# A change to a kernel

A Trainium2 kernel in raw Bass for eight cores. Each change is traced through the code before it is run; then its result is given, and at the end why.

## The inputs

From the reference program:

~~~python
kernel_name = 'mk_adaln_d1_jaxref_1024_43c8be'
def setup_inputs(seed: int = 0):
    np.random.seed(seed)
    _w = jnp.asarray
    def _L0_attn_setup():
        import jax, jax.numpy as jnp
        import numpy as np
        D_MODEL, N_HEADS, N_KV, HEAD_DIM, D_LAT = (1024, 8, 2, 128, 32)
        N_REP = N_HEADS // N_KV
        B, T = (2, 2048)
        key = jax.random.key(seed)
        ks = jax.random.split(key, 8)
        s = lambda fan_in: 1.0 / np.sqrt(fan_in)
        return {'x': jax.random.normal(ks[0], (B, T, D_MODEL), jnp.float32), 'wq': jax.random.normal(ks[1], (D_MODEL, N_HEADS * HEAD_DIM), jnp.float32) * s(D_MODEL), 'wk_down': jax.random.normal(ks[2], (D_MODEL, N_KV * D_LAT), jnp.float32) * s(D_MODEL), 'wv_down': jax.random.normal(ks[3], (D_MODEL, N_KV * D_LAT), jnp.float32) * s(D_MODEL), 'wk_up': jax.random.normal(ks[4], (D_LAT, HEAD_DIM), jnp.float32) * s(D_LAT), 'wv_up': jax.random.normal(ks[5], (D_LAT, HEAD_DIM), jnp.float32) * s(D_LAT), 'wo': jax.random.normal(ks[6], (N_HEADS * HEAD_DIM, D_MODEL), jnp.float32) * s(N_HEADS * HEAD_DIM)}
    _L0_attn_in = _L0_attn_setup()
    def _L0_ffn_setup():
        import jax, jax.numpy as jnp
        import numpy as np
        TOP_K = 2
        key = jax.random.key(seed)
        ks = jax.random.split(key, 8)
        B, T, D, H, E = (2, 2048, 1024, 512, 8)
        s = 1.0 / np.sqrt(D)
        return {'x': jax.random.normal(ks[0], (B, T, D), dtype=jnp.float32), 'W_g': jax.random.normal(ks[1], (D, E), dtype=jnp.float32) * s, 'W_gate': jax.random.normal(ks[2], (E, D, H), dtype=jnp.float32) * s, 'W_up': jax.random.normal(ks[3], (E, D, H), dtype=jnp.float32) * s, 'W_down': jax.random.normal(ks[4], (E, H, D), dtype=jnp.float32) * (1.0 / np.sqrt(H)), 'W_shared_gate': jax.random.normal(ks[5], (D, H), dtype=jnp.float32) * s, 'W_shared_up': jax.random.normal(ks[6], (D, H), dtype=jnp.float32) * s, 'W_shared_down': jax.random.normal(ks[7], (H, D), dtype=jnp.float32) * (1.0 / np.sqrt(H))}
    _L0_ffn_in = _L0_ffn_setup()
    _L0_c = _w((lambda *s: np.random.randn(*s).astype(np.float32) * 0.05)(8, 1024))
    _L0_wmod = _w((lambda *s: np.random.randn(*s).astype(np.float32) * 0.05)(1024, 6 * 1024) * (1024 ** -0.5))
    _d = {
        "L0_attn_x": _L0_attn_in["x"],
        "L0_attn_wq": _L0_attn_in["wq"],
        "L0_attn_wk_down": _L0_attn_in["wk_down"],
        "L0_attn_wv_down": _L0_attn_in["wv_down"],
        "L0_attn_wk_up": _L0_attn_in["wk_up"],
        "L0_attn_wv_up": _L0_attn_in["wv_up"],
        "L0_attn_wo": _L0_attn_in["wo"],
        "L0_ffn_W_g": _L0_ffn_in["W_g"],
        "L0_ffn_W_gate": _L0_ffn_in["W_gate"],
        "L0_ffn_W_up": _L0_ffn_in["W_up"],
        "L0_ffn_W_down": _L0_ffn_in["W_down"],
        "L0_ffn_W_shared_gate": _L0_ffn_in["W_shared_gate"],
        "L0_ffn_W_shared_up": _L0_ffn_in["W_shared_up"],
        "L0_ffn_W_shared_down": _L0_ffn_in["W_shared_down"],
        "L0_c": _L0_c,
        "L0_wmod": _L0_wmod,
    }
    _x0 = _d["L0_attn_x"]
    _d["L0_attn_x"] = jax.random.normal(jax.random.fold_in(jax.random.key(seed), 1), (8, 2048, 1024), dtype=_x0.dtype)
    del _x0
    return _d
~~~

## The kernel

This version passes the check below. Parts that the changes do not touch are left out, as marked.

~~~python
import numpy as np
import ml_dtypes
from contextlib import ExitStack
import concourse.bass as bass
import concourse.mybir as mybir
from concourse.bass_utils import run_bass_kernel_spmd
F32 = mybir.dt.float32
BF16 = mybir.dt.bfloat16
AX = mybir.AxisListType.X
ALU = mybir.AluOpType
ACT = mybir.ActivationFunctionType
T = 2048
# ... lines 13 to 28 left out
UNITS = [(c, p, j) for c in range(4) for p in range(4) for j in range(4 * c + 4)]
UNO = {u: n for n, u in enumerate(UNITS)}
NU = len(UNITS)
def units_to(c):
    return sum(4 * (4 * b + 4) for b in range(c))
def unit_span(u):
    c, p, j = UNITS[u]
# ... lines 36 to 87 left out
def attention(c):
    s = []
    for u in range(units_to(c), units_to(c + 1)):
        s.append(("u", u))
        for back in (3,):
            v = u - back
            if v >= 0 and UNITS[v][2] == 4 * UNITS[v][0] + 3:
                s.append(("nz", UNITS[v][0], UNITS[v][1]))
# ... lines 96 to 162 left out
def schedule():
# ... lines 164 to 194 left out
    s += [("pv", NU - 2), ("pv", NU - 1), ("nz", 3, 3), ("tail", 0), ("xt", 0)]
# ... lines 196 to 217 left out
        if x[0] in ("u", "tail"):
            new = 1 if x[0] == "u" else 2
            if new != phase:
                phase, n = new, 0
        if x[0] in ("wup", "wqt", "wqf", "mc", "mr", "wo", "tr", "kn", "qn", "out", "xr", "rt") or (x[0] == "pj" and x[3] == 0):
            at[x] = rings[phase][n % len(rings[phase])]
            n += 1
            if x[0] == "pj":
                for k in range(1, 4):
                    at[x[:3] + (k,)] = at[x]
    return at
def build_program():
    nc = bass.Bass("TRN2", target_bir_lowering=False, dynamic_dma_scratch_size=8192)
    dx = nc.dram_tensor("x", [T, D], F32, kind="ExternalInput")
    dwq = nc.dram_tensor("wq", [D, D], F32, kind="ExternalInput")
    dwkd = nc.dram_tensor("wk_down", [D, 64], F32, kind="ExternalInput")
    dwvd = nc.dram_tensor("wv_down", [D, 64], F32, kind="ExternalInput")
    dwku = nc.dram_tensor("wk_up", [LAT, 128], F32, kind="ExternalInput")
    dwvu = nc.dram_tensor("wv_up", [LAT, 128], F32, kind="ExternalInput")
    dwo = nc.dram_tensor("wo", [D, D], F32, kind="ExternalInput")
    dwg = nc.dram_tensor("w_g", [D, E], F32, kind="ExternalInput")
    dwgate = nc.dram_tensor("w_gate", [E, D, HE], F32, kind="ExternalInput")
    dwup = nc.dram_tensor("w_up", [E, D, HE], F32, kind="ExternalInput")
    dwdown = nc.dram_tensor("w_down", [E, HE, D], F32, kind="ExternalInput")
    dwsg = nc.dram_tensor("w_sg", [D, HE], F32, kind="ExternalInput")
    dwsu = nc.dram_tensor("w_su", [D, HE], F32, kind="ExternalInput")
    dwsd = nc.dram_tensor("w_sd", [HE, D], F32, kind="ExternalInput")
    dc_in = nc.dram_tensor("c_row", [D], F32, kind="ExternalInput")
    dwmod = nc.dram_tensor("wmod", [D, 6 * D], F32, kind="ExternalInput")
    d_h2 = nc.dram_tensor("h2_rows", [T, D], BF16, kind="Internal")
    dy = nc.dram_tensor("y", [T + 128, D], F32, kind="ExternalOutput")
    bf = ml_dtypes.bfloat16
    ii, jj = np.indices((128, 128))
    ob_np = np.zeros((128, 5, 8), np.float32)
    for p in range(4):
        ob_np[0:32, p, p] = 1.0
        ob_np[64:96, p, 4 + p] = 1.0
    ob_np[0:32, 4, 0:4] = 1.0
# ... lines 256 to 262 stand in the diff
    d_tri = nc.inline_tensor((ii < jj).astype(np.float32).astype(bf), name="c_tri")
    lane = np.arange(128, dtype=np.float32)
    minus = np.where((lane == 32) | (lane == 96), -1.0, 0.0)
    d_lane = nc.inline_tensor(np.stack([lane, T + lane, -(T + lane), -0.5 + 0 * lane, minus, 1e-30 + 0 * lane], 1)
                              .astype(np.float32), name="c_lane")
    ctx = ExitStack()
    with ctx:
        def sb(name, shape, dt):
            return nc.alloc_sbuf_tensor(name, shape, dt)
        def sem(name):
            return ctx.enter_context(nc.semaphore(name))
        base, _top = nc.bump_sbuf(220800)
        def at(name, shape, dt, off):
            return nc.alloc_sbuf_tensor_at(name, shape, dt, offset=base + off)
        w_q = [at("w_q%d" % q, [128, 7 * SLOT_ELEMS + 4 * HE], BF16, 4096 * q) for q in range(6)]
        def w_of(k, e):
            o = SLOT_ELEMS * phys(e) + HE * (k % 4)
            return w_q[k // 4][:, o:o + HE]
        def w_region(r):
            o = SLOT_ELEMS * (r // 6)
            return w_q[r % 6][:, o:o + 4 * HE]
        def every_fourth(rows, dc):
            o = 512 * (dc // 4)
            return rows[:, o:o + 512].rearrange("p (a u) -> p u a", u=4)[:, dc % 4, :]
        def low(name, shape, dt, page, off=0):
            return at(name, shape, dt, 4096 * (LOW + page) + off)
        def high(name, shape, dt, page, off=0):
            return at(name, shape, dt, 4096 * (UPP + PLACE.get(page, page)) + off)
        wm = low("wm", [128, 8, D], F32, 0)
        xr = low("xr", [128, NXR, D], F32, 8)
        hT = low("hT", [128, 8, 2 * D], BF16, 16)
        q_aug = high("q_aug", [128, 2, 2 * D], BF16, 0)
        k_aug = high("k_aug", [128, T], BF16, 2)
        va = high("va", [128, 16, 64], BF16, 3)
        ones32 = high("ones32", [128, 128], F32, 3, 2048)
        wupT = high("wupT", [128, 2, 32], BF16, 3, 2560)
        k2 = high("k2", [128, 512], BF16, 3, 2688)
        wq_aug = [high("wq_aug%d" % h, [128, 4, 4, 128], BF16, 4 + h) for h in range(2)]
        xTr = [high("xTr%d" % k, [128, NDC, 128], BF16, 4, 2048 * k) for k in range(2)]
# ... lines 302 to 307 left out
        masked = high("masked", [128, 128], BF16, 9, 3584)
# ... lines 309 to 343 left out
        identb = at("identb", [128, 128], BF16, 198656)
# ... lines 345 to 375 left out
        nb = at("nb", [128, 4, D], BF16, 212736)
        pT = at("pT", [128, 4, 2, 512], BF16, 200448)
        h_rows = [xg[:, 0, :], xg[:, 1, :]] + [high("h_rows%d" % k, [128, D], BF16, 0, 2048 * (k - 2))[:, :] for k in (2, 3)]
        y_rows = [yb[:, 0, :], yb[:, 1, :], high("y_rows2", [128, D], F32, 2)[:, :]]
        nln = at("nln", [8, 512], F32, 208640)
        bbf = at("bbf", [8, 512], BF16, 210688)
        rl = at("rl", [128, 512], F32, 208640)
        rr = at("rr", [128, 512], F32, 210688)
        sp = [ctx.enter_context(nc.psum_tensor("sp%d" % i, [128, 2, 512], F32)) for i in range(2)]
        ps = [sp[i // 2][:, i % 2, :] for i in range(4)]
        ps += [ctx.enter_context(nc.psum_tensor("ps%d" % i, [128, 512], F32))[:, :] for i in range(4, 8)]
        psb = [p.bitcast(BF16) for p in ps]
        d_const, d_id, d_c = sem("d_const"), sem("d_id"), sem("d_c")
        d_x = [sem("d_x%d" % k) for k in range(NXR)]
        d_mod = [sem("d_mod%d" % k) for k in range(8)]
        d_wup, d_kd, d_kv = sem("d_wup"), sem("d_kd"), sem("d_kv")
        d_wq = [sem("d_wq%d" % k) for k in range(8)]
        d_wo = [sem("d_wo%d" % k) for k in range(2)]
        d_bound = [sem("d_bound%d" % k) for k in range(2)]
        d_xw = [sem("d_xw%d" % k) for k in range(NX)]
        d_x1 = [sem("d_x1%d" % k) for k in range(NX)]
        d_h2w = [sem("d_h2w%d" % k) for k in range(2)]
        d_hg = [sem("d_hg%d" % k) for k in range(4)]
        d_yl = [sem("d_yl%d" % k) for k in range(4)]
        d_y = [sem("d_y%d" % k) for k in range(4)]
        d_xg = [sem("d_xg%d" % k) for k in range(2)]
        d_wsd = [sem("d_wsd%d" % k) for k in range(2)]
        d_ws, d_w7 = sem("d_ws"), sem("d_w7")
        d_wm = [sem("d_w_" + m) for m in ("gate", "up", "down")]
        d_sc = [sem("d_sc%d" % k) for k in range(2)]
        p_mod, p_wup = sem("p_mod"), sem("p_wup")
        p_wqt, p_wqm, p_wo, p_tr = sem("p_wqt"), sem("p_wqm"), sem("p_wo"), sem("p_tr")
        p_proj, p_nrm = sem("p_proj"), sem("p_nrm")
        p_s, p_pv, p_out = sem("p_s"), sem("p_pv"), sem("p_out")
        p_xr, p_rt, p_rank, p_map = sem("p_xr"), sem("p_rt"), sem("p_rank"), sem("p_map")
        p_xt, p_g, p_u, p_at, p_dn = sem("p_xt"), sem("p_g"), sem("p_u"), sem("p_at"), sem("p_dn")
        v_self, v_init = sem("v_self"), sem("v_init")
        p_row, v_row = sem("p_row"), sem("v_row")
        v_macc, v_mod, v_wup, v_wo = sem("v_macc"), sem("v_mod"), sem("v_wup"), sem("v_wo")
# ... lines 415 to 420 stand in the diff
        v_act, v_y = sem("v_act"), sem("v_y")
        a_c, a_n1, a_hT = sem("a_c"), sem("a_n1"), sem("a_hT")
        a_wqT, a_wq, a_proj, a_bd = sem("a_wqT"), sem("a_wq"), sem("a_proj"), sem("a_bd")
        a_exp, a_ln, a_rd, a_rexp, a_silu = sem("a_exp"), sem("a_ln"), sem("a_rd"), sem("a_rexp"), sem("a_silu")
        a_xt, a_aT, a_hot, a_xr = sem("a_xt"), sem("a_aT"), sem("a_hot"), sem("a_xr")
        g_rs1, g_rstd, g_n1 = sem("g_rs1"), sem("g_rstd"), sem("g_n1")
        g_wsd, g_part = sem("g_wsd"), sem("g_part")
        SCHED = schedule()
        XB = banks(SCHED)
        def y_place(t):
            return xw[ORDER[t] % NX][:, :] if ORDER[t] >= KEPT else y_rows[Y_AT[t]]
        def xr_done(i):
            return (v_xr, i + 1) if i < KEPT else (a_xr, i - KEPT + 1)
        def n1_done(i):
            return (a_n1, i + 1) if i < 4 else (g_n1, i - 3)
        def hT_at(dc, lo, w):
            c, o = lo // 512, 512 * (dc % 4) + lo % 512
            return hT[:, 2 * c + dc // 4, o:o + w]
        PROJ_DONE = {}
        for c in range(4):
            for n_, r in enumerate((4, 0, 2)):
                PROJ_DONE[(c, r)] = (a_proj, 3 * c + n_ + 1)
            for n_, r in enumerate((1, 3, 5)):
                PROJ_DONE[(c, r)] = (v_proj, 3 * c + n_ + 1)
        PRO = {4: 1, 0: 2, 1: 3, 2: 4, 3: 5, 5: 6}
        with nc.Block() as block:
            @block.sync
            def _(sync):
                wmod_k = dwmod.ap().rearrange("(p k) n -> k p n", k=8)
                def load_mod(m):
                    for k in range(8):
                        if m:
                            sync.wait_ge(v_macc, 8 * (m - 1) + k + 1)
                        sync.dma_start(out=wm[:, k, 0:D], in_=wmod_k[k, :, D * MCOL[m]:D * (MCOL[m] + 1)]
                                       ).then_inc(d_mod[k], 16)
                def load_x1(i):
                    if i >= NXR:
                        sync.wait_ge(*n1_done(i - NXR))
                    sync.dma_start(out=xr[:, i % NXR, 0:D], in_=dx[128 * i:128 * (i + 1), :]).then_inc(d_x[i % NXR], 16)
# ... lines 460 to 483 left out
                def load_h2(t):
# ... lines 485 to 487 left out
                    elif k < 2:
                        sync.wait_ge(p_pv, NU)
# ... lines 490 to 493 left out
                def load_y(t):
# ... lines 495 to 499 left out
                    else:
                        sync.wait_ge(p_pv, NU)
# ... lines 502 to 530 left out
            @block.gpsimd
            def _(gpsimd):
# ... lines 533 to 541 left out
                def factors(c):
                    gs = slice(4 * c, 4 * c + 4)
                    gpsimd.wait_ge(v_st, c + 1)
                    if c == 0:
                        gpsimd.wait_ge(d_const, 80)
                    gpsimd.tensor_tensor(st_l[:, gs, 2:3].rearrange("p a b -> p (a b)"),
                                         st_l[:, gs, 1:2].rearrange("p a b -> p (a b)"),
                                         lane_c[:, 3:4].to_broadcast([128, 4]), ALU.pow).then_inc(g_rs1, 1)
                    gpsimd.wait_ge(g_rs1, 2 * c + 1)
                    gpsimd.tensor_tensor(st_l[:, gs, 3:4], st_l[:, gs, 0:1], st_l[:, gs, 2:3],
                                         ALU.mult).then_inc(g_rs1, 1)
                def rstd(i):
                    gpsimd.wait_ge(v_mv, i + 1)
                    gpsimd.tensor_tensor(st_mv[:, i, 1:2], st_mv[:, i, 1:2], lane_c[:, 3:4], ALU.pow).then_inc(g_rstd, 1)
                def normalise1(i):
                    if i < 4:
                        return
                    gpsimd.wait_ge(g_rs1, 2 * (i // 4) + 2)
                    gpsimd.wait_ge(p_tr, 4 * (i // 4))
                    gpsimd.tensor_scalar(nb[:, i % 4, :], xr[:, i % NXR, 0:D], st_l[:, i, 2:3], st_l[:, i, 3:4],
                                         ALU.mult, ALU.add).then_inc(g_n1, 1)
                def fetch(region, e, q):
                    if q < 4:
                        side, src = q // 2, (dwsg, dwsu)[q // 2] if e == E else (dwgate, dwup)[q // 2][e]
                        rows = src.rearrange("(h p k) n -> h p k n", h=2, k=4)[q % 2]
                        dst = w_region(region).rearrange("p (k n) -> p k n", k=4)
                    else:
                        side = 2
                        rows = dwdown[e].rearrange("(c p) n -> p c n", p=128)[:, 2 * (q % 2):2 * (q % 2) + 2, :]
                        dst = w_region(region).rearrange("p (c n) -> p c n", c=2)
                    done = d_ws if e == E else d_w7 if e == 7 else d_wm[side]
                    gpsimd.dma_start(out=dst, in_=rows).then_inc(done, 16)
                def weights_last(q):
                    gpsimd.wait_ge(p_dn, 2 * NT)
                    fetch(q, 7, q)
                def weights(half, k):
                    region = UPP + PLACE.get(k, k) if half else k
                    if half == LOW:
                        if k < 8:
                            gpsimd.wait_ge(v_macc, 48)
                        elif k < 16:
                            gpsimd.wait_ge(*n1_done(k))
                        else:
# ... lines 585 to 592 stand in the diff
                        gpsimd.wait_ge(p_pv, NU)
                    elif k in (4, 5, 22):
                        gpsimd.wait_ge(p_map, 4)
                    elif k in (7, 10):
                        gpsimd.wait_ge(p_out, 2 * NT)
                    elif k == 11:
                        gpsimd.wait_ge(v_h2, NT)
                    elif k in (6, 14):
                        gpsimd.wait_ge(p_row, 8)
                    elif k in (8, 23):
                        gpsimd.wait_ge(v_tab, 1)
                    elif k in (12, 13):
                        gpsimd.wait_ge(g_wsd, 8)
                        gpsimd.wait_ge(v_row, 8)
                    elif k == 15:
                        gpsimd.wait_ge(p_wup, 1)
                    elif k == 16:
                        gpsimd.wait_ge(v_kvb, 1)
                    elif k == 17:
                        gpsimd.wait_ge(p_mod, 2)
                    elif k in (18, 19, 20, 21):
                        gpsimd.wait_ge(d_x1[k - 18], 16 * (NT // NX))
                    fetch(region, *held(region))
                def scale_wsd(n):
                    if n == 0:
                        gpsimd.wait_ge(v_macc, 48)
                        gpsimd.wait_ge(v_row, 8)
                    gpsimd.wait_ge(d_wsd[n % 2], 16 * (n // 2 + 1))
                    cols = slice(512 * (n % 2), 512 * (n % 2 + 1))
                    gpsimd.tensor_tensor(w_of(16 + n, E), wsd_in[n % 2][:], gbv[:, cols],
                                         ALU.mult).then_inc(g_wsd, 1)
                def weight_parts(q):
                    gpsimd.wait_ge(v_hot, q + 1)
                    hot = r_map[q % 2][:, :, 2, :]
                    for k in range(3):
                        part = r_hi[:, k, 8 * q:8 * q + 8, None].to_broadcast([128, 8, NR])
                        gpsimd.tensor_tensor(r_map[q % 2][:, :, 3 + k, :], hot, part, ALU.mult).then_inc(g_part, 1)
                def gather(t):
# ... lines 631 to 677 left out
            @block.tensor
            def _(pe):
# ... lines 680 to 692 left out
                def wq_transpose(dc):
# ... lines 694 to 696 left out
                    for h in range(8):
                        t = pe.transpose(psb[b][:, 128 * h:128 * (h + 1)],
                                         wq_in[dc // 2][:, D * (dc % 2) + 128 * h:D * (dc % 2) + 128 * (h + 1)], identb[:])
# ... lines 700 to 728 left out
                def wo_fold(grp, dch):
# ... lines 730 to 734 left out
                    for n, h in enumerate((2 * grp, 4 + 2 * grp, 2 * grp + 1, 5 + 2 * grp)):
                        t = pe.matmul(ps[b][32 * n:32 * n + 32, :], wupT[:, 1, :],
                                      wo_in[:, h // 2, D * (h % 2) + 512 * dch:D * (h % 2) + 512 * (dch + 1)],
                                      start=True, stop=True, skip_group_check=True)
                    t.then_inc(p_wo, 1)
                    freed[b] = (v_wo, 2 * grp + dch + 1)
                def norm_transpose(c, q):
# ... lines 742 to 745 left out
                    for u in range(2):
                        for i in range(4):
                            o = 512 * u + 128 * i
                            t = pe.transpose(psb[b][:, o:o + 128],
                                             nb[:, i, :].rearrange("p (a k) -> p k a", k=8)[:, 2 * q + u, :], identb[:])
# ... lines 751 to 763 left out
                        for dc in (2 * part, 2 * part + 1):
                            w = wkv_bf[:, dc, :] if r == 4 else wq_aug[dc // 4][:, dc % 4, r, :]
                            t = pe.matmul(ps[b], w, hT_at(dc, 512 * c, 512), start=(dc == 0), stop=(dc == NDC - 1))
                    else:
                        for dc in range(NDC):
                            t = pe.matmul(ps[b][:, 64 * part:64 * (part + 1)], hT_at(dc, 512 * c + 128 * part, 128),
                                          wv_bf[:, dc, :], start=(dc == 0), stop=(dc == NDC - 1))
                    if part == 3:
                        t.then_inc(p_proj, 1)
                        freed[b] = PROJ_DONE[(c, r)]
                def k_norm(c):
                    pe.wait_ge(v_k2, c + 1)
                    if c == 0:
                        pe.wait_ge(d_const, 80)
                    b = XB[("kn", c)]
                    claim(b)
                    pe.matmul(ps[b][0:8, :], ob[:, 4, :], k2[:], start=True, stop=True).then_inc(p_nrm, 1)
                    freed[b] = (v_knm, 2 * c + 1)
                def q_norm(c):
                    pe.wait_ge(v_q2, c + 1)
                    b = XB[("qn", c)]
                    claim(b)
                    for p in range(4):
                        t = pe.matmul(ps[b][0:8, :], ob[:, p, :], q2[:, p, :], start=(p == 0), stop=(p == 3))
                    t.then_inc(p_nrm, 1)
                    freed[b] = (a_bd, 2 * c + 1)
                def scores(u):
                    c, p, j = UNITS[u]
                    lo, w = unit_span(u)
                    if u == units_to(c):
                        for k in range(2):
                            pe.wait_ge(d_bound[k], 16 * (c + 1))
                        pe.wait_ge(a_proj, 3 * (c + 1))
                        pe.wait_ge(v_proj, 3 * (c + 1))
                    for hh in range(2):
                        claim(2 * (u % 2) + hh)
                    q0 = D * p // 2 + lo % 512
                    for hh in range(2):
                        dst = sp[u % 2][:, hh, 0:w]
# ... lines 803 to 812 stand in the diff
                def values(u):
                    c, p, j = UNITS[u]
# ... lines 815 to 821 stand in the diff
                        lhsT = va[:, j, 32 * n:32 * (n + 1)] if n < 2 else onesb[:, 0:32]
                        t = pe.matmul(ps[zb][32 * n:32 * (n + 1), o:o + w], lhsT, pT[:, u % 4, n % 2, 0:w],
                                      start=(j == 0), stop=(j == 4 * c + 3), skip_group_check=True)
                    t.then_inc(p_pv, 1)
                    if j == 4 * c + 3:
                        freed[zb] = (v_z, 4 * c + p + 1)
                def out(i, dch):
                    pe.wait_ge(v_z, 4 * (i // 4 + 1))
                    if i == 0:
                        pe.wait_ge(v_wo, 4)
                    b = XB[("out", i, dch)]
                    claim(b)
                    for pk in range(2):
                        t = pe.matmul(ps[b], z_sb[pk][:, 128 * i:128 * (i + 1)],
                                      wo_pk[:, pk, 512 * dch:512 * (dch + 1)], start=(pk == 0), stop=(pk == 1))
                    t.then_inc(p_out, 1)
                    freed[b] = (v_x1, 2 * i + dch + 1)
                def router_transpose(i):
                    pe.wait_ge(v_h2, i + 1)
                    b = XB[("xr", i)]
                    claim(b)
                    for dc in range(NDC):
                        m = pe.transpose(psb[b][:, 128 * dc:128 * (dc + 1)],
                                         every_fourth(h2o[:, i % 2, :], dc), identb[:])
                    m.then_inc(p_xr, 1)
                    freed[b] = xr_done(i)
                def router(i):
                    pe.wait_ge(*xr_done(i))
                    b = XB[("rt", i)]
                    claim(b)
                    for dc in range(NDC):
                        t = pe.matmul(ps[b][:, 0:8], xTr[i % 2][:, dc, :], wg_bf[:, dc, :],
                                      start=(dc == 0), stop=(dc == NDC - 1))
                    t.then_inc(p_rt, 1)
                    freed[b] = (v_lg, i + 1)
                def rank():
                    pe.wait_ge(v_top, 1)
                    claim(3)
# ... lines 860 to 862 left out
                    for n in range(2, NT + 1):
                        pe.matmul(ps[3][:, E * n:end], onesb[:], cols[:, E:E + end - E * n],
                                  start=False, stop=False, skip_group_check=True)
# ... lines 866 to 881 left out
                def x_transpose(t):
# ... lines 883 to 889 left out
                    for dc in range(NDC):
                        m = pe.transpose(psb[4][:, 128 * dc:128 * (dc + 1)], every_fourth(rows, dc), identb[:])
# ... lines 892 to 941 left out
                def act_transpose(t):
                    pe.wait_ge(v_act, t + 1)
                    claim(5)
                    for hc in range(4):
                        m = pe.transpose(psb[5][:, 128 * hc:128 * (hc + 1)], act_s[:, 128 * hc:128 * (hc + 1)],
                                         identb[:])
# ... lines 948 to 962 left out
                for item in SCHED:
# ... lines 964 to 988 left out
                    elif kind == "pv":
# ... lines 990 to 1010 left out
            @block.vector
            def _(vec):
# ... lines 1013 to 1017 left out
                def mod_sum(m, k):
                    vec.wait_ge(d_mod[k], 16 * (m + 1))
                    if k == 0:
# ... lines 1021 to 1028 left out
                        t = vec.tensor_scalar(acc[m][:], wm[:, k, 0:D], c_si32[:, k:k + 1], None, ALU.mult)
                    else:
                        vec.wait_ge(v_macc, 8 * m + k)
                        t = vec.scalar_tensor_tensor(acc[m][:], wm[:, k, 0:D], c_si32[:, k:k + 1], acc[m][:],
                                                     ALU.mult, ALU.add)
# ... lines 1034 to 1046 left out
                def mod_rows(m, dch):
# ... lines 1048 to 1054 left out
                    if m in (2, 5):
                        if dch:
                            vec.wait_ge(v_row, 2 * (m - 2) + 1)
                        then(vec.tensor_scalar(rsg[:, :], row, 0.0, 2.0, ALU.is_ge, ALU.mult))
                        then(vec.scalar_tensor_tensor(rfac[:, :], rsg[:, :], -1.0, row, ALU.add, ALU.mult))
                        then(vec.tensor_scalar_max(rfac[:, :], rfac[:, :], 0.25))
                        vec.scalar_tensor_tensor(gbv[:, cols], rsg[:, :], -1.0, rfac[:, :], ALU.add,
                                                 ALU.mult).then_inc(v_row, 1)
# ... lines 1063 to 1066 left out
                def wo_fold(grp, dch):
# ... lines 1068 to 1070 left out
                    vec.tensor_tensor(wo_pk[:, grp, cols], ps[XB[("wo", grp, dch)]], gbv[:, cols], ALU.mult).then_inc(v_wo, 1)
# ... lines 1072 to 1080 left out
                def hT_copy(c, q):
                    if c == 0:
                        vec.wait_ge(v_mod, 2)
                    dc = 2 * q + 1
                    vec.wait_ge(p_tr, 4 * c + q + 1)
                    vec.wait_ge(a_hT, 4 * c + q + 1)
                    vec.tensor_scalar(hT_at(dc, 512 * c, 512), psb[XB[("tr", c, q)]][:, 512:1024], ca_col[:, dc:dc + 1],
                                      sa_col[:, dc:dc + 1], ALU.mult, ALU.add).then_inc(v_hT, 1)
                def q_slot(c, r):
                    return q_aug[:, c % 2, 512 * r:512 * (r + 1)]
                def project(c, r):
                    if r not in (1, 3, 5):
                        return
                    vec.wait_ge(p_proj, 6 * c + PRO[r])
                    bank = ps[XB[("pj", c, r, 3)]]
                    if r < 4:
                        if c >= 2:
                            vec.wait_ge(p_s, units_to(c - 1))
                        t = vec.tensor_copy(q_slot(c, r), bank)
                    else:
                        t = vec.tensor_copy(va[:, 4 * c:4 * c + 4, :].rearrange("p a n -> p (a n)"), bank[:, 0:256])
                    t.then_inc(v_proj, 1)
                def k_square(c):
                    vec.wait_ge(a_proj, 3 * c + 1)
                    if c:
                        vec.wait_ge(p_nrm, 2 * c)
                    ks = k_aug[:, 512 * c:512 * (c + 1)]
                    vec.tensor_tensor(k2[:], ks, ks, ALU.mult).then_inc(v_k2, 1)
                def q_square(c):
                    vec.wait_ge(a_proj, 3 * c + 3)
                    vec.wait_ge(v_proj, 3 * c + 2)
                    if c == 0:
                        vec.wait_ge(p_wqt, 8)
                    else:
                        vec.wait_ge(p_nrm, 2 * c)
                    qs = q_aug[:, c % 2, 0:T]
                    vec.tensor_tensor(q2[:].rearrange("p a b -> p (a b)"), qs, qs, ALU.mult).then_inc(v_q2, 1)
                def k_norm(c):
                    vec.wait_ge(p_nrm, 2 * c + 1)
                    if c == 0:
                        vec.wait_ge(d_const, 80)
# ... lines 1122 to 1127 stand in the diff
                        vec.wait_ge(p_wqt, 8)
                    ro = 64 * (p % 2)
                    vec.tensor_tensor(z_sb[p // 2][ro:ro + 64, 512 * c:512 * (c + 1)], ps[4 + p % 2][0:64, :],
                                      rr[64:128, :], ALU.mult).then_inc(v_z, 1)
                def out(i, dch):
                    if dch == 0:
                        vec.wait_ge(d_xw[i % NX], 16 * (i // NX + 1))
                    cols = slice(512 * dch, 512 * (dch + 1))
                    vec.wait_ge(p_out, 2 * i + dch + 1)
                    vec.tensor_tensor(xw[i % NX][:, cols], xw[i % NX][:, cols], ps[XB[("out", i, dch)]],
                                      ALU.add).then_inc(v_x1, 1)
                def stat(i):
                    vec.wait_ge(v_x1, 2 * (i + 1))
                    vec.bn_stats(st_bn[:, i % 2, 0, :], xw[i % NX][:, 0:512])
                    then(vec.bn_stats(st_bn[:, i % 2, 1, :], xw[i % NX][:, 512:1024]))
                    then(vec.bn_aggr(st_mv[:, i, :], st_bn[:, i % 2, :, :].rearrange("p a b -> p (a b)")))
                    vec.tensor_scalar_add(st_mv[:, i, 1:2], st_mv[:, i, 1:2], EPS).then_inc(v_mv, 1)
                def normalise(i):
                    if i == 0:
                        vec.wait_ge(v_row, 6)
                        vec.wait_ge(p_nrm, 8)
                        vec.wait_ge(p_proj, 24)
                    else:
                        vec.wait_ge(v_h2, i)
                    vec.wait_ge(v_mv, i + 1)
                    vec.scalar_tensor_tensor(lnt[:], xw[i % NX][:], st_mv[:, i, 0:1], ca1[:], ALU.subtract,
                                             ALU.mult).then_inc(v_ln, 1)
                    if i >= 2:
                        vec.wait_ge(d_h2w[i % 2], 16 * (i // 2))
                        vec.wait_ge(p_xr, i - 1)
                    vec.wait_ge(v_ln, i + 1)
                    vec.wait_ge(g_rstd, i + 1)
                    vec.scalar_tensor_tensor(h2o[:, i % 2, :], lnt[:], st_mv[:, i, 1:2], sab[:], ALU.mult,
                                             ALU.add).then_inc(v_h2, 1)
                def router_copy(i):
                    vec.wait_ge(p_xr, i + 1)
                    if i == 0:
                        vec.wait_ge(p_proj, 24)
# ... lines 1166 to 1171 left out
                def per_tile(v):
                    return v[:, :, None].to_broadcast([128, NT, E])
# ... lines 1174 to 1179 left out
                def pick(k):
# ... lines 1181 to 1183 left out
                    then(vec.tensor_tensor(r_v[:], r_v[:], e8[:, None, :].to_broadcast([128, NT, E]), ALU.mult))
                    then(vec.tensor_reduce(r_n[:], r_v[:], AX, ALU.min))
                    then(vec.tensor_tensor(sel[:], r_v[:], per_tile(r_n[:]), ALU.is_equal))
                def top_one():
# ... lines 1188 to 1192 left out
                    then(vec.tensor_tensor(r_p[:], r_p[:], per_tile(r_m[:]), ALU.mult))
                    pick(0)
                def top_two():
                    then(vec.scalar_tensor_tensor(r_p[:], r_s1[:], -2.0, r_p[:], ALU.mult, ALU.add))
# ... lines 1197 to 1205 left out
                def expert_starts():
# ... lines 1207 to 1209 left out
                    then(vec.tensor_tensor(r_gt[:], tiles[:, :, None].to_broadcast([128, E, 16]),
                                           iota[:, None, 0:16].to_broadcast([128, E, 16]), ALU.is_gt))
                    then(vec.reduce_sum(tiles, r_gt[:], axis=AX))
                    then(vec.tensor_tensor(r_lt[:], iota[:, None, 0:E].to_broadcast([128, E, E]),
                                           iota[:, 0:E, None].to_broadcast([128, E, E]), ALU.is_lt))
                    then(vec.tensor_tensor(r_lt[:], r_lt[:], tiles[:, None, :].to_broadcast([128, E, E]), ALU.mult))
                    then(vec.reduce_sum(first, r_lt[:], axis=AX))
                    then(vec.tensor_tensor(last, first, tiles, ALU.add))
                def token_slots():
                    first = r_cnt[:, 1, :]
                    vec.scalar_tensor_tensor(r_slot[:], first[:, None, :].to_broadcast([128, NT, E]), 128.0,
                                             ps[3][:, 0:E * NT].rearrange("p (a b) -> p a b", b=E),
                                             ALU.mult, ALU.add).then_inc(v_slot, 1)
                    vec.wait_ge(v_slot, 1)
                    for k, sel in enumerate((r_s1, r_s2)):
                        then(vec.tensor_tensor(sel[:], sel[:], r_slot[:], ALU.mult))
# ... lines 1226 to 1231 left out
                def one_hots(q):
# ... lines 1233 to 1240 left out
                    vec.tensor_tensor(r_map[b][:, :, 2, :], r_tf[:, part, None].to_broadcast([128, 8, NR]),
                                      iota[:, None, 0:NR].to_broadcast([128, 8, NR]), ALU.is_equal).then_inc(v_hot, 1)
                    vec.tensor_tensor(r_col[b][:], r_rf[:, part, None].to_broadcast([128, 8, 128]),
                                      iota[:, None, :].to_broadcast([128, 8, 128]), ALU.is_equal)
                    vec.wait_ge(v_hot, q + 1)
                    vec.tensor_tensor(r_map[b][:, :, 1, :], r_map[b][:, :, 2, :],
                                      iota[:, 8 * b:8 * b + 8, None].to_broadcast([128, 8, NR]),
                                      ALU.mult).then_inc(v_col, 1)
                def slot_tables():
# ... lines 1250 to 1252 left out
                    then(vec.scalar_tensor_tensor(r_tok[:], r_mp[:, 1, :], 128.0, r_mp[:, 0, :], ALU.mult, ALU.add))
                    vec.tensor_copy(idx_g[:], r_tok[:])
                    then(vec.tensor_scalar(r_pad[:], r_mp[:, 2, :], lane_c[:, 2:3], lane_c[:, 1:2],
                                           ALU.mult, ALU.add))
                    then(vec.tensor_tensor(r_pad[:], r_pad[:], r_tok[:], ALU.add))
                    vec.tensor_scalar_mul(idx_s[:, 0, :], r_pad[:], 2.0)
                    then(vec.tensor_scalar(idx_s[:, 1, :], r_pad[:], 2.0, 1.0, ALU.mult, ALU.add))
                    then(vec.tensor_tensor(r_pad[:], r_mp[:, 3, :], r_mp[:, 4, :], ALU.add))
                    vec.tensor_tensor(w_slot[:], r_pad[:], r_mp[:, 5, :], ALU.add)
                    then(vec.tensor_tensor(r_eg[:], last[:, None, :].to_broadcast([128, NR, E]),
                                           iota[:, 0:NR, None].to_broadcast([128, NR, E]), ALU.is_le))
                    then(vec.reduce_sum(r_ex[:, 0, :], r_eg[:], axis=AX))
                    then(vec.tensor_scalar(r_ex[:, 1, :], r_ex[:, 0, :], float(E - 1), -float(8 * SLOT_ELEMS),
                                           ALU.is_ge, ALU.mult))
                    then(vec.tensor_scalar(r_ex[:, 2, :], r_ex[:, 0, :], float(E - 1), 1.0, ALU.min, ALU.add))
                    then(vec.scalar_tensor_tensor(r_ex[:, 0, :], r_ex[:, 2, :], float(SLOT_ELEMS), r_ex[:, 1, :],
                                                  ALU.mult, ALU.add))
                    vec.tensor_copy(w_addr[:], r_ex[:, 0, :]).then_inc(v_tab, 1)
                def gated(t):
# ... lines 1272 to 1275 left out
                    vec.tensor_tensor(act_s[:], ps[1][:, :], silu_s[:], ALU.mult).then_inc(v_act, 1)
                def down(t):
# ... lines 1278 to 1284 left out
                    for dch in range(2):
                        cols = slice(512 * dch, 512 * (dch + 1))
                        if r > 1:
                            vec.wait_ge(d_sc[dch], 16 * (r - 1))
                        vec.wait_ge(p_dn, 2 * t + dch + 1)
                        if t < NT:
                            row = y_place(t)[:, cols]
                            vec.tensor_tensor(row, row, ps[6 + dch][:, :], ALU.add).then_inc(v_y, 1)
                        else:
                            vec.scalar_tensor_tensor(yb[:, t % 2, cols], ps[6 + dch][:, :], w_slot[:, r:r + 1],
                                                     gbv[:, cols], ALU.mult, ALU.mult).then_inc(v_y, 1)
                vec.memset(ones32[:], 1.0)
                vec.memset(onesb[:], 1.0)
                vec.memset(wq_aug[0][:], 0.0)
                vec.memset(wq_aug[1][:], 0.0).then_inc(v_init, 1)
                then(vec.memset(wkv_bf[:], 0.0))
                vec.wait_ge(d_kd, 16)
                for g in range(2):
                    t = vec.tensor_copy(wkv_bf[:, :, 64 * g:64 * g + 32], wk_in[:, :, 32 * g:32 * g + 32])
                t.then_inc(v_kvb, 1)
                for item in SCHED:
                    kind, n = item[0], item[1]
                    if kind == "ma":
                        mod_sum(n, item[2])
                    elif kind == "wup":
                        wup()
                    elif kind == "mc":
                        mod_columns(n)
                    elif kind == "mr":
                        mod_rows(n, item[2])
                    elif kind == "wo":
                        wo_fold(n, item[2])
                    elif kind == "st":
                        stats(n)
                    elif kind == "tr":
                        hT_copy(n, item[2])
                    elif kind == "pj" and item[3] == 3:
                        project(n, item[2])
                    elif kind == "k2":
                        k_square(n)
                    elif kind == "q2":
# ... lines 1326 to 1331 stand in the diff
                        out(n, item[2])
                    elif kind == "stat":
                        stat(n)
                    elif kind == "n":
                        normalise(n)
                    elif kind == "xr" and n < KEPT:
                        router_copy(n)
                    elif kind == "rt":
                        logits(n)
                    elif kind == "s_a":
                        top_sub()
                    elif kind == "s_b":
                        (top_one, top_two)[n]()
                    elif kind == "s_d":
                        (split_weights, expert_starts, token_slots)[n]()
                    elif kind == "hot":
                        one_hots(n)
                    elif kind == "s_f":
                        slot_tables()
                    elif kind == "u2":
                        gated(n)
                    elif kind == "dn":
                        down(n)
            @block.scalar
            def _(act):
                act.dma_start(out=c_sb[:], in_=dc_in.ap().rearrange("(p k) -> p k", k=8)).then_inc(d_c, 16)
                act.dma_start(out=wku_s[:, 0, :], in_=dwku[:, :]).then_inc(d_wup, 16)
                act.dma_start(out=wku_s[:, 1, :], in_=dwvu[:, :]).then_inc(d_wup, 16)
                act.dma_start(out=ident32[:], in_=d_ident32[:, :]).then_inc(d_id, 16)
                act.dma_start(out=identb[:], in_=d_identb[:, :]).then_inc(d_id, 16)
                act.dma_start(out=lane_c[:], in_=d_lane[:, :]).then_inc(d_const, 16)
                act.dma_start(out=ob[:].rearrange("p a b -> p (a b)"), in_=d_ob[:, :]).then_inc(d_const, 16)
                act.dma_start(out=masked[:], in_=d_mask[:, :]).then_inc(d_const, 16)
                act.dma_start(out=iota[:], in_=d_iota[:, :]).then_inc(d_const, 16)
                act.dma_start(out=tri[:], in_=d_tri[:, :]).then_inc(d_const, 16)
                act.wait_ge(d_c, 16)
                act.activation(c_si32[:], c_sb[:], ACT.Silu).then_inc(a_c, 1)
                def wq_copy(dc):
# ... lines 1370 to 1392 left out
                def project(c, r):
# ... lines 1394 to 1397 left out
                    if r == 4:
                        if c == 0:
                            act.wait_ge(d_const, 80)
# ... lines 1401 to 1420 left out
                def exponent(u):
# ... lines 1422 to 1425 left out
                    act.activation(pT[:, u % 4, :, 0:w], sp[u % 2][:, :, 0:w], ACT.Exp).then_inc(a_exp, 1)
# ... lines 1427 to 1445 left out
                def x_copy(t):
                    act.wait_ge(p_xt, t + 1)
                    if t < 2:
                        act.wait_ge(p_pv, NU)
# ... lines 1450 to 1499 left out
def kernel(**inputs):
    nc = _get_program()
    f32 = lambda a: np.ascontiguousarray(np.asarray(a, dtype=np.float32))
# ... lines 1503 to 1521 left out
    for core in range(8):
        m = dict(shared)
        m["x"] = np.ascontiguousarray(x[core])
        m["c_row"] = np.ascontiguousarray(c[core])
        in_maps.append(m)
    res = run_bass_kernel_spmd(nc, in_maps, core_ids=list(range(8)))
    return np.stack([res.results[i]["y"][:T] for i in range(8)], axis=0)
~~~

## The check

Each version is built for the chip and then run in the instruction-level simulator with its race detector on. The run must end, and the outputs must be finite and agree with the reference within bounds. A version can fail by a data race, a semaphore race, a deadlock, NaN or inf, wrong values, a read of memory that it has not written, or a refusal by the build. The simulator fills memory that was never written with NaN and refuses most reads of bytes that still belong to an earlier tile.

## Change 1, to the kernel above

~~~diff
--- before.py
+++ after.py
@@ -256,7 +256,7 @@
     ob_np[64:96, 4, 4:8] = 1.0
     ob_np = ob_np.reshape(128, 40)
     d_ident32 = nc.inline_tensor(np.eye(128, dtype=np.float32), name="c_ident32")
-    d_mask = nc.inline_tensor(np.where(jj >= ii, 0.0, -30000.0).astype(np.float32).astype(bf), name="c_mask")
+    d_mask = nc.inline_tensor(np.where(jj >= ii, 1.0, 0.0).astype(np.float32).astype(bf), name="c_mask")
     d_ob = nc.inline_tensor(ob_np.astype(bf), name="c_ob")
     d_identb = nc.inline_tensor(np.eye(128, dtype=np.float32).astype(bf), name="c_identb")
     d_iota = nc.inline_tensor(jj.astype(np.float32).astype(bf), name="c_iota")
@@ -415,6 +415,7 @@
         v_st, v_hT, v_proj = sem("v_st"), sem("v_hT"), sem("v_proj")
         v_k2, v_knm, v_q2, v_kvb = sem("v_k2"), sem("v_knm"), sem("v_q2"), sem("v_kvb")
         v_z, v_x1, v_xr, v_h2 = sem("v_z"), sem("v_x1"), sem("v_xr"), sem("v_h2")
+        v_msk = sem("v_msk")
         v_mv, v_ln, v_lg = sem("v_mv"), sem("v_ln"), sem("v_lg")
         v_sub, v_top, v_hot, v_tab = sem("v_sub"), sem("v_top"), sem("v_hot"), sem("v_tab")
         v_slot, v_col = sem("v_slot"), sem("v_col")
@@ -585,8 +586,10 @@
                             gpsimd.wait_ge(p_proj, 6 * ((k - 16) // 2 + 1))
                     elif k == 0:
                         gpsimd.wait_ge(p_xt, 6)
-                    elif k in (1, 9):
+                    elif k == 1:
                         gpsimd.wait_ge(p_s, NU)
+                    elif k == 9:
+                        gpsimd.wait_ge(v_msk, 4 * 16)
                     elif k == 2:
                         gpsimd.wait_ge(d_y[k], 16 * Y_USES[k])
                     elif k == 3:
@@ -803,10 +806,6 @@
                         rows = slice(64 * hh, 64 * hh + 64)
                         t = pe.matmul(dst, k_aug[rows, 128 * j:128 * (j + 1)], q_aug[rows, c % 2, q0:q0 + w],
                                       start=True, stop=True)
-                    if j >= 4 * c:
-                        for hh in range(2):
-                            t = pe.matmul(sp[u % 2][:, hh, 0:128], identb[:], masked[:], start=False, stop=True,
-                                          skip_group_check=True)
                     t.then_inc(p_s, 1)
                     for hh in range(2):
                         freed[2 * (u % 2) + hh] = (a_exp, u + 1)
@@ -815,7 +814,10 @@
                     lo, w = unit_span(u)
                     zb = 4 + p % 2
                     o = lo - 512 * c
-                    pe.wait_ge(a_exp, u + 1)
+                    if j >= 4 * c:
+                        pe.wait_ge(v_msk, 16 * c + 4 * p + j - 4 * c + 1)
+                    else:
+                        pe.wait_ge(a_exp, u + 1)
                     if j == 0:
                         claim(zb)
                     for n in range(4):
@@ -1122,6 +1124,16 @@
                     vec.reduce_max(knm[:, 0, c:c + 1], ps[XB[("kn", c)]][0:8, :], axis=AX).then_inc(v_knm, 1)
                     vec.wait_ge(v_knm, 2 * c + 1)
                     vec.reduce_max(knm[:, 1, c:c + 1], knm[:, 0, 0:c + 1], axis=AX).then_inc(v_knm, 1)
+                def triangle(u):
+                    c, p, j = UNITS[u]
+                    if j < 4 * c:
+                        return
+                    vec.wait_ge(a_exp, u + 1)
+                    if u == 0:
+                        vec.wait_ge(d_const, 80)
+                    block = pT[:, u % 4, :, 0:128]
+                    vec.tensor_tensor(block, block, masked[:, None, :].to_broadcast([128, 2, 128]),
+                                      ALU.mult).then_inc(v_msk, 1)
                 def divide(c, p):
                     vec.wait_ge(a_rd, 4 * c + p + 1)
                     if c == 0 and p == 0:
@@ -1326,6 +1338,10 @@
                         q_square(n)
                     elif kind == "kn":
                         k_norm(n)
+                    elif kind == "u" and n:
+                        triangle(n - 1)
+                    elif kind == "pv" and n == NU - 2:
+                        triangle(NU - 1)
                     elif kind == "nz":
                         divide(n, item[2])
                     elif kind == "out":
~~~

### Trace

1. The diff, in order.
 - `d_mask` changes from 0/-30000 to 1/0, bf16, [128,128], still inline.
 - A new semaphore `v_msk`.
 - GpSimd `weights`, upper half: `k == 1` keeps `p_s >= NU`; `k == 9` now waits `v_msk >= 64`.
 - `scores` drops the two `identb` x `masked` matmuls into `sp[u % 2][:, hh, 0:128]`.
 - `values` waits `v_msk` at `16*c + 4*p + j - 4*c + 1` for diagonal units and `a_exp` otherwise.
 - Vector gains `triangle(u)`, which multiplies `pT[:, u % 4, :, 0:128]` in place by `masked`.
 - Vector dispatch: `triangle(n - 1)` at `("u", n)` with n > 0, and `triangle(NU - 1)` at `("pv", NU - 2)`.

2. Mask values. Is the kept side the same? The old array had 0 where jj >= ii; the new one has 1 there. In the old matmul `identb` is stationary, so row ii is the key partition and jj the query column, added at columns 0:128 of each half. The new product uses partition = key row and column = query in the same 0:128 of both halves. Orientation and place agree. Both 1 and 0 are exact in bf16.

3. Does dropping the -30000 let exp overflow? Masked scores are now exponentiated at full size, and inf times 0 would give NaN. The shift comes from norms: `vec.reduce_max(knm[:, 1, c:c + 1], knm[:, 0, 0:c + 1], axis=AX)` takes the largest key norm over chunks 0 through c, and chunk c holds all keys of the diagonal blocks, later ones included. So the bound covers the masked pairs too, as far as printed; the ScalarE lines that turn it into the shift are left out. A norm bound does not depend on causality. The exponentials there stay finite and the multiply sets them to 0. The ones rows (`onesb[:, 0:32]`) read the same masked `pT`, so numerator and sum agree.

4. PSUM after the removal. The score matmuls have `start=True, stop=True`, so nothing needs the later accumulation. `t` is now the hh = 1 score matmul for every unit, as it already was for off-diagonal ones. The Trainium skill's TensorE page states that matmuls complete in program order, so `p_s` from the last covers both halves. `freed[...] = (a_exp, u + 1)` still names the only PSUM reader, because `triangle` reads SBUF.

5. Count of `v_msk`. UNITS runs c, p, j; each (c, p) has j = 0..4c+3 with the last four diagonal.
 - u = 0, (0,0,0): wait 0+0+0+1 = 1, and `triangle(0)` is increment 1.
 - (0,0,3): 4. (0,1,0): 5, the fifth.
 - (1,0,4): 16+0+0+1 = 17, after 16 increments in chunk 0.
 - (2,3,11): 32+12+3+1 = 48.
 - (3,3,15): 48+12+3+1 = 64.
 `triangle` returns early for j < 4c, so increments number 64 and match `4 * 16`. Only Vector increments it, in order, and nothing clears it, so no other increment can meet a wait.

6. Ordering on `pT`. ScalarE writes slot u % 4 over w columns and posts `a_exp` u+1. Vector waits `vec.wait_ge(a_exp, u + 1)`, rewrites columns 0:128 and posts `v_msk`. TensorE waits that count, so both the rewritten block and the rest of the row are ordered before its reads. The slot's next writer is `exponent(u + 4)`. Its wait lines are left out; the slot was already read by `values(u)`, and the new Vector access lies before that read, so any wait on `p_pv` for it covers the triangle too. No lines near `triangle` on Vector touch `pT`.

7. First read of `masked`. The DMA into it is one of five on `d_const` (lane_c, ob, masked, iota, tri), 80 in full. `triangle(0)` is diagonal (c = 0, j = 0), so `if u == 0: vec.wait_ge(d_const, 80)` does run, and later calls follow it in Vector order.

8. Last read of `masked` against the weights. It sits at page 9, offset 3584, 256 bytes; `weights(UPP, 9)` overwrites that page. The final read is `triangle(NU - 1)`, which posts 64, exactly the wait. Could another tenant of page 9 have relied on `p_s >= NU`? Increment 64 follows `a_exp >= NU`, and the last exponent reads the scores whose completion is `p_s` NU, so the older order is implied.

9. Legality. The operands are SBUF bf16, [128,2,128], both starting at partition 0. `masked[:, None, :].to_broadcast(...)` has the form of `e8[:, None, :].to_broadcast([128, NT, E])`. The output equals input 0 element for element, and `tensor_tensor` has no split-port mode by the VectorE page. No buffer grows. The first 128 columns exist for every diagonal unit, since the old mask matmul wrote the same 0:128.

10. Can the new TensorE wait on Vector form a cycle? The tail `("pv", NU - 2), ("pv", NU - 1)` implies that `("u", n)` does `values(n - 2)`; the TensorE dispatch is left out. At `("u", n)` TensorE needs `triangle(n - 2)`, which Vector runs at `("u", n - 1)`. That in turn needs `a_exp` n-1, from scores issued at `("u", n - 2)`.
 - First trip: `values(0)` at u = 2, `triangle(0)` at u = 1.
 - Middle, u = 16 (the start of chunk 1): `triangle(15)` runs here; `values(15)` is at u = 17.
 - Last: `values(NU - 2)` at `("pv", NU - 2)` needs the triangle from `("u", NU - 1)`; `values(NU - 1)` at `("pv", NU - 1)` needs the one from `("pv", NU - 2)`.
 Every dependence points to an earlier item.

11. Division and ring slots. `nz` stands after unit v + 3, while `values(v)` is at v + 2 and `triangle(v)` at v + 1, so `divide` does not precede what it needs. A `claim(zb)` for a new p needs the divide of p - 2, whose last unit L gives `nz` at L + 3; with four units per p the claim is at L + 7. `exponent(u)` reuses a slot four units on, and `values(u - 4)` is at u - 2. On GpSimd the k = 9 wait is later than before, but neighbours such as k = 3 wait on `p_pv >= NU`, which is later still. The order of GpSimd's items is left out; nothing printed puts a Vector need behind that fetch.

12. Weighing. No fault emerges. The riskiest new access is the in-place write to `pT` between ScalarE and TensorE, closed by `vec.wait_ge(a_exp, u + 1)` and the `v_msk` wait in `values`. The residual risk lies in the unprinted dispatch and shift lines. The forecast is a pass.

Verdict before the run: it passes the check (chance of passing: 88 in 100).

### Result

The version passed the check. It also gave the right result on a Trainium2 chip.

## Why change 1 passed

A near version failed with a data race:

~~~text
RaceCondition: Single-core race (core 0)
WRITE(w_q3_46) without proper synchronization with prior op READ(masked_74) which is DVE instruction #381, but this WRITE is only synchronized with DVE instructions through #379. The current op is SDMA packets on SWDGE queue 0 (qPoolDynamic) engines 0,1,2,3,4,5,6,7,8,9,10,11,12,13,14,15 (#48 on engine 0).
Prior Instruction I-9890 : DVE TensorTensor out=[dt.bfloat16@pT_153_set+2048:[[4096, 128], [512, 2], [1, 128]]] in=[dt.bfloat16@pT_153_set+2048:[[4096, 128], [512, 2], [1, 128]], dt.bfloat16@masked_74_set:[[128, 128], [0, 2], [1, 128]]] op=AluOpType.mult  update:S[v_msk]++1
[cut]
~~~

From that version to this one:

~~~diff
--- before.py
+++ after.py
@@ -587,6 +587,8 @@
                     elif k == 0:
                         gpsimd.wait_ge(p_xt, 6)
-                    elif k in (1, 9):
+                    elif k == 1:
                         gpsimd.wait_ge(p_s, NU)
+                    elif k == 9:
+                        gpsimd.wait_ge(v_msk, 4 * 16)
                     elif k == 2:
                         gpsimd.wait_ge(d_y[k], 16 * Y_USES[k])
~~~

The easiest break is the lifetime of `masked`. Its reader moves from TensorE, in the mask matmuls of `scores`, the last of which gave the increment of `p_s`, to Vector, in `triangle`, which runs after `a_exp`. `masked` lies in page 9 of the upper half, which the fetch under `k == 9` overwrites. `p_s` reaching `NU` shows only that the last scores are done; the last multiplies on Vector come later.

The line that holds it is `gpsimd.wait_ge(v_msk, 4 * 16)`. `triangle` increments `v_msk` once for each of the 4 x 4 x 4 = 64 diagonal units, and `triangle(NU - 1)` gives the 64th, so the wait covers every read of `masked`.

The near version kept `elif k in (1, 9):` with `gpsimd.wait_ge(p_s, NU)`. Its message names the pair: WRITE(w_q3_46), a DMA on `qPoolDynamic`, against READ(masked_74) by DVE instruction #381, a TensorTensor that multiplies a `pT` block and updates `v_msk`. The write was synchronised with DVE only through #379.

The rule comes from the code and the message: a buffer may be overwritten from another engine only after a wait that covers its last reader, on whichever engine that reader now runs.

The trace in hindsight. The forecast was right. Step 8 decided it: 64 increments, the last from `triangle(NU - 1)`, against a wait for 64, with the older `p_s` order implied. Step 5's counts hold on recount: 1, 4, 5, 17, 48 and 64.

Step 11 gives only the tightest case in "with four units per p the claim is at L + 7": chunk 0 alone has four units per p; in general there are 4c + 4, which puts that claim at L + 4c + 7, so `nz` at L + 3 still precedes it.

Steps 3, 6, 10 and 11 rested partly on left-out lines: the shift, the wait before `exponent` rewrites `pT`, TensorE's dispatch and GpSimd's order. The pass settles those doubts for the simulator, and the separate chip run gave the right result.

To carry over. When a constant's last reader moves to another engine, find which later transfer reuses the constant's bytes, and check that its wait counts the new reader's final increment rather than the old reader's.
